# A change to a kernel

A Trainium2 kernel in raw Bass. Each change is traced through the code before it is run; then its result is given, and at the end why.

## The inputs

The reference program's inputs, by name, type and shape:

~~~text
x: float32 [16, 56, 128]
ctx_1024: float32 [16, 1500, 128]
mask_BxSxS2_if1: int32 [16, 56, 1500]
g_xattn: float32 [1]
g_ffn: float32 [1]
L0_xattn_qw: float32 [128, 128]
L0_xattn_qb: float32 [128]
L0_xattn_kw: float32 [128, 128]
L0_xattn_kb: float32 [128]
L0_xattn_vw: float32 [128, 128]
L0_xattn_vb: float32 [128]
L0_xattn_ow: float32 [128, 128]
L0_xattn_ob: float32 [128]
L0_ffn_gate_w: float32 [128, 8]
L0_ffn_bias: float32 [8]
L0_ffn_up_w: float32 [8, 128, 512]
L0_ffn_up_b: float32 [8, 512]
L0_ffn_down_w: float32 [8, 512, 128]
L0_ffn_down_b: float32 [8, 128]
L0_ffn_sw_up: float32 [128, 512]
L0_ffn_sb_up: float32 [512]
L0_ffn_sw_down: float32 [512, 128]
L0_ffn_sb_down: float32 [128]
~~~

## The kernel

This version passes the check below. Parts that the changes do not touch are left out, as marked.

~~~python
from contextlib import ExitStack
import numpy as np
import concourse.bass as bass
from concourse import mybir
ALU = mybir.AluOpType
ACT = mybir.ActivationFunctionType
F32 = mybir.dt.float32
F16 = mybir.dt.float16
I32 = mybir.dt.int32
AX = mybir.AxisListType
P = 128
B, S, D, H = 16, 56, 128, 16
DH = D // H
NK = 1500
HK = NK // 2
KT = 12
KLAST = NK - (KT - 1) * P
PAIRS = H // 2
# ... lines 19 to 22 left out
MROW = 64
ONEROW = 96
QSPLIT = ONEROW - MROW
NR = S + 1
ROWS = MROW + NR
NCH = 3
CH = 512
NB = 3
VW = DH + 1
CG = 4
CW = 32
# ... lines 34 to 36 left out
BIG = 32768.0
# ... lines 38 to 49 left out
def constants():
    row = np.arange(P)
    group, lane = row // CW, row % CW
    own = (lane[:, None] // VW == np.arange(HG)).astype(np.float32)
    first = group * CW
    den = np.stack([np.where(lane < HG * VW, first + lane // VW * VW, first), first])
    spread = (row[:, None, None] == den[None]).astype(np.float32)
    skip = np.insert(np.eye(S, dtype=np.float32), QSPLIT, 0.0, axis=0)
    mask_row = np.zeros((P, S), np.float32)
    for h in range(2):
        mask_row[MROW * h:MROW * h + NR] = skip
    halves = np.zeros((P, 2, S), np.float16)
    for h in range(2):
        halves[CW * h:CW * h + CW, h] = 1
        halves[MROW:MROW + NR, h] = skip.astype(np.float16) * np.float16(BIG)
    rank = np.tile(np.arange(E, 0, -1, dtype=np.float32), (P, TT))
    return {
        "c_f32": np.concatenate([np.eye(P, dtype=np.float32), spread.reshape(P, 2 * P), own], axis=1),
        "c_rows": mask_row,
        "c_ident_h": np.eye(QW, dtype=np.float16),
# ... lines 70 to 72 left out
def flamingo_kernel(nc, d, out):
    with ExitStack() as ctx:
        def sb(name, shape, dt=F32):
            return ctx.enter_context(nc.sbuf_tensor(name, shape, dt))
        def sem(name):
            return ctx.enter_context(nc.semaphore(name))
        c_f32 = sb("c_f32", [P, P + 2 * P + HG])
        ident = c_f32[:, 0:P]
        spread = c_f32[:, P:3 * P].rearrange("p (r m) -> p r m", r=2)
        own = c_f32[:, 3 * P:3 * P + HG]
# ... lines 83 to 93 stand in the diff
        warm = sb("warm", [P, 1])
        mask_raw = sb("mask_raw", [P, HK], I32)
        mask_abs = sb("mask_abs", [P, 1])
        any_row = sb("any_row", [P, S], F16)
        any_key = sb("any_key", [P, 2, S], F16)
        mask_add = sb("mask_add", [P, HK], F16)
# ... lines 100 to 105 stand in the diff
        qrs = sb("qrs", [P, NB, PAIRS, 2, S], F16)
        v_ext = sb("v_ext", [P, NB, KT, VPAD])
        own_pv = sb("own_pv", [P, HG, S])
        sums = sb("sums", [P, 2, S])
        max_part = sb("max_part", [QW, PAIRS, NCH])
        neg_max = sb("neg_max", [QW, PAIRS], F16)
        probs = sb("probs", [P, 4, HQ])
# ... lines 113 to 130 left out
        lnT = xnT = ctxT[:, NB - 1, 0:TOK]
        q_hi, q_lo = [probs[:, x, 0:TOK // 2].bitcast(F16) for x in range(2)]
# ... lines 133 to 139 left out
        spent = [keys[:, u, :, :].rearrange("p a k -> p (a k)") for u in range(NB)]
# ... lines 141 to 145 left out
        down_b = k_raw[0:1, 0:NE * D]
        bias_p, bias_lo = k_hi[0:2, 0:NE * D], k_lo[0:1, 0:NE * D]
        hid_raw = [probs[:, i, :] for i in range(3)]
        ring = ctx.enter_context(nc.psum_tensor("ring", [P, 3, 512], F32))
        st = ctx.enter_context(nc.psum_tensor("st", [P, 2, 2, 512], F32))
        pv = ctx.enter_context(nc.psum_tensor("pv", [P, 512], F32))
        pv_own = pv[:, 0:HG * S].rearrange("p (i q) -> p i q", i=HG)
        pv_last = pv[:, HG * S:(HG + 1) * S]
# ... lines 154 to 160 stand in the diff
        k_made k_raw_stored k_hi_made k_lo_made v_made v_stored
        scored max_read max_merged max_turned max_copied
        st_made exps_done pv_done masked pv_read sums_done spread_made recip_done attn_stored
        ffn_consts bias_loaded bias_scaled bias_hi_done bias_lo_done bias_moved
        gates_tanh projected x1_done ffn_stats ffn_step ffn_ln_done xn_turned xn_copied
        gate_made score_raw score_done route_step route_done
# ... lines 167 to 170 left out
        ctx_loaded = [sem(f"s_ctx_loaded{u}") for u in range(NB)]
        mask_placed = [sem(f"s_mask_placed{u}") for u in range(NB)]
        keys_placed = [sem(f"s_keys_placed{u}") for u in range(NB)]
        up_loaded = [sem(f"s_up_loaded{u}") for u in range(2)]
        down_loaded = [sem(f"s_down_loaded{u}") for u in range(2)]
        block = ctx.enter_context(nc.Block())
        def turn(k, u):
            return k - u + 2
        def buf(b, off):
# ... lines 180 to 185 stand in the diff
            return not isinstance(k, int) or 0 <= k + off < B
        def tile_keys(j):
            return P if j < KT - 1 else KLAST
        def chunk(c):
            return slice(c * CH, min((c + 1) * CH, NK))
        def width(c):
# ... lines 192 to 195 left out
        S_STEPS = [[m for m, place in enumerate(S_ORDER) if place[0] == j] for j in range(KT)]
        SCORES = PAIRS * NCH
        K_STEPS, ANY_STEP, V_STEPS, ATTN_STEP, TURN_STEP = (0, 1, 2), 3, (4, 5, 6), 8, 11
        NORM_STEP, RECIP_STEP = 1, 8
        def sp_load_ctx(sp, k, u):
            sp.dma_start(ctxT[:, u, :], d["ctx"][bass.ds(k, 1), :, :].rearrange("b d k -> d (b k)"))\
                .then_inc(ctx_loaded[u], 16)
# ... lines 203 to 208 stand in the diff
                sp.wait_ge(s["v_made"], NCH * (k + 1))
# ... lines 210 to 226 stand in the diff
                        .then_inc(keys_placed[w], 16)
        def pe_k(pe, b, c):
            k, u, t = b
            w = buf(b, 2)
            if c == 0:
                pe.wait_ge(ctx_loaded[w], 16 * (lap(b, 2) + 1))
                if has(k, -2):
                    pe.wait_ge(s["recip_done"], k - 1)
                elif not known(k, 0):
                    pe.wait_ge(s["v_stored"], NCH * (k + 1))
                elif not known(k, -1):
                    pe.wait_ge(s["any_done"], 1)
            elif not known(k, -1):
                pe.wait_ge(s["k_raw_stored"], NCH * (k + 1) + c)
            nc.tensor.matmul((first_k[c] if known(k, -1) else misc)[:, 0:width(c)], w_qkv[:, 1, :], ctxT[:, w, chunk(c)],
                             start=True, stop=True).then_inc(s["k_made"], 1)
        def pe_any(pe, b):
            k, u, t = b
            if not known(k, -1):
                pe.wait_ge(s["k_raw_stored"], NCH * (k + 2))
            pe.wait_ge(s["any_row_done"], k + 3)
            nc.tensor.matmul(misc[:, 0:S], ones_h[:, :], any_row[:, :], start=True, stop=True)\
                .then_inc(s["any_spread"], 1)
        def pe_attn(pe, b):
            k, u, t = b
            if has(k, 1):
                pe.wait_ge(s["v_stored"], NCH * (k + 2))
# ... lines 254 to 260 left out
        def pe_v(pe, b, c, half):
            k, u, t = b
            if c == 0 and not half:
                if has(k, 2):
# ... lines 265 to 267 left out
            elif not half:
                pe.wait_ge(s["v_stored"], NCH * (k + 1) + c)
            for i in range(2 * half, 2 * half + 2):
                j = 4 * c + i
                m = tile_keys(j)
                mm = nc.tensor.matmul(misc[0:m, i * P:(i + 1) * P], ctxT[:, buf(b, 1), j * P:j * P + m],
                                      w_qkv[:, 2, :], start=True, stop=True)
            if half:
                mm.then_inc(s["v_made"], 1)
        def pe_score(pe, b, m):
            k, u, t = b
            w = buf(b, 1)
# ... lines 280 to 286 stand in the diff
            elif not known(k, 0):
                pe.wait_ge(s["max_copied"], k + 1)
            nc.tensor.matmul(ring[0:QW, m % 2, 0:width(c)], qrs[0:ROWS, w, p, :, :].rearrange("r h q -> r (h q)"),
                             keys[0:ROWS, w, p, chunk(c)], start=True, stop=True).then_inc(s["scored"], 1)
        def pe_max_row(pe, b):
            k, u, t = b
            pe.wait_ge(s["max_merged"], k + 2)
            for p in range(PAIRS):
                mm = nc.tensor.matmul(ring[ONEROW:ONEROW + 1, p // 4, QW * (p % 4):QW * (p % 4 + 1)],
                                      neg_max[:, p:p + 1], ident_h[:, :], start=True, stop=True)
            mm.then_inc(s["max_turned"], 1)
        def pe_scores_t(pe, b, j):
# ... lines 299 to 302 left out
            if j >= 2 or not known(k, 1):
                pe.wait_ge(s["exps_done"], KT * k + j - 1)
            for p in range(PAIRS):
                mm = nc.tensor.matmul(st[0:m, j % 2, p // 4, QW * (p % 4):QW * (p % 4 + 1)],
                                      keys[0:ROWS, u, p, j * P:j * P + m],
                                      qrs[0:ROWS, u, p, :, :].rearrange("r h q -> r (h q)"),
                                      start=True, stop=True)
            mm.then_inc(s["st_made"], 1)
        def pe_pv(pe, b, j):
            k, u, t = b
            m = tile_keys(j)
            pe.wait_ge(s["exps_done"], KT * k + j + 1)
            if j == 0:
                pe.wait_ge(s["v_stored"], NCH * (k + 1))
                if not known(k, 1):
                    pe.wait_ge(s["pv_read"], 2 * k)
            first = [(g, 0) for g in range(CG)] + [(g, 1) for g in range(CG)]
            for g, last in first if j == 0 else PV_ORDER:
                rows = slice(CW * g, CW * (g + 1))
                h, n = (WIDE + g, 1) if last else (HG * g, HG)
                mm = nc.tensor.matmul(pv[rows, last * HG * S:last * HG * S + n * S],
                                      v_ext[0:m, u, j, VW * h:VW * h + CW],
                                      probs[0:m, j % 4, S * h:S * (h + n)],
                                      start=(j == 0 and not last), stop=(j == KT - 1), skip_group_check=True)
# ... lines 327 to 329 left out
        def pe_pv_pair(pe, b, j):
            k, u, t = b
            if j % 2 and j > LAG and has(k, 0):
                for i in (j - LAG - 1, j - LAG):
                    pe_pv(pe, b, i)
            if j == LAG - 1 and has(k, -1):
                for i in range(KT - LAG, KT):
                    pe_pv(pe, (k - 1, buf(b, -1), None), i)
        def pe_slot(pe, b, j, x):
            if has(b[0], 1):
# ... lines 340 to 348 left out
            if (k, j) == (B - 1, 8):
                pe.wait_ge(s["max_copied"], B)
                pe_turn_xn(pe, GROUPS[0])
            if (k, j) == (B - 1, 9):
                pe_turn_xn(pe, GROUPS[1])
        def pe_unit(pe, b):
# ... lines 355 to 361 stand in the diff
                    pe_scores_t(pe, b, j)
                pe_slot(pe, b, j, 1)
                if k >= B - 2:
                    pe_ready_tiles(pe, k, j)
                if j == ANY_STEP and has(k, 2):
                    pe_any(pe, b)
                if j == ATTN_STEP and has(k, -1):
                    pe_attn(pe, b)
                if j in V_STEPS:
                    if has(k, 1):
                        pe_v(pe, b, V_STEPS.index(j), 0)
                    pe_slot(pe, b, j, 2)
                    if has(k, 1):
                        pe_v(pe, b, V_STEPS.index(j), 1)
                pe_slot(pe, b, j, 3)
                pe_pv_pair(pe, b, j)
                pe_slot(pe, b, j, 4)
                if j == TURN_STEP and has(k, 1):
                    pe_max_row(pe, b)
# ... lines 381 to 388 stand in the diff
            k, u, t = b
            act.wait_ge(s["v_made"], NCH * (k + 1) + c + 1)
            if not known(k, 2):
                act.wait_ge(s["pv_done"], KT * (k - 1))
            src = misc[:, :].rearrange("p (i h w) -> p i h w", i=4, w=DH)
            dst = v_ext[:, buf(b, 1), 4 * c:4 * c + 4, 0:H * VW].rearrange("p i (h w) -> p i h w", w=VW)
            full = 4 if c < NCH - 1 else 3
            op = nc.scalar.activation(dst[:, 0:full, :, 1:VW], src[:, 0:full, :, :], ACT.Copy)
            if c == NCH - 1:
                op = nc.scalar.activation(dst[0:KLAST, 3, :, 1:VW], src[0:KLAST, 3, :, :], ACT.Copy)
            op.then_inc(s["v_stored"], 1)
        def act_max_row(act, b):
            k, u, t = b
            act.wait_ge(s["max_turned"], k + 2)
            nc.scalar.activation(qrs[ONEROW:ONEROW + 1, buf(b, 1), :, :, :]
                                 .rearrange("r (x p) h q -> r x (p h q)", x=2),
                                 ring[ONEROW:ONEROW + 1, 0:2, 0:4 * QW], ACT.Copy).then_inc(s["max_copied"], 1)
        def act_exp(act, b, j):
            k, u, t = b
            m = tile_keys(j)
            act.wait_ge(s["st_made"], KT * k + j + 1)
            if j >= 4 or not known(k, 1):
                act.wait_ge(s["pv_done"], KT * k + j - 3)
            nc.scalar.activation(probs[0:m, j % 4, :].rearrange("p (h c) -> p h c", h=2),
                                 st[0:m, j % 2, :, 0:HQ // 2], ACT.Exp).then_inc(s["exps_done"], 1)
        def act_unit(act, b):
            k, u, t = b
            for j in range(KT):
                if j in K_STEPS and has(k, 2):
                    act_k(act, b, K_STEPS.index(j))
                if has(k, 0):
                    act_exp(act, b, j)
                if j in V_STEPS and has(k, 1):
                    act_v(act, b, V_STEPS.index(j))
                if j == TURN_STEP and has(k, 1):
                    act_max_row(act, b)
# ... lines 425 to 433 stand in the diff
            dve.wait_ge(s["mask_abs_done"], k + 3)
            if not known(k, -1):
                dve.wait_ge(s["any_spread"], k + 2)
            nc.vector.tensor_scalar(any_row[:, :], c_rows[:, :], mask_abs[:, 0:1], 0.0,
                                    ALU.mult, ALU.is_gt).then_inc(s["any_row_done"], 1)
        def dve_any(dve, b):
            k, u, t = b
            dve.wait_ge(s["any_spread"], k + 3)
            if not known(k, -1):
                dve.wait_ge(s["qrs_made"], k + 2)
            nc.vector.scalar_tensor_tensor(out=any_key[:, :, :], in0=misc[:, 0:S].unsqueeze(1).to_broadcast([P, 2, S]),
                                           scalar=1.0, in1=halves[:, :, :], op0=ALU.min,
                                           op1=ALU.mult).then_inc(s["any_done"], 1)
        def dve_max(dve, b, m):
            k, u, t = b
            c, p = divmod(m, PAIRS)
            dve.wait_ge(s["scored"], SCORES * (k + 1) + m + 1)
            nc.vector.tensor_reduce(max_part[:, p, c:c + 1], ring[0:QW, m % 2, 0:width(c)], AX.X,
                                    ALU.max).then_inc(s["max_read"], 1)
        def dve_merge_max(dve, b):
            k, u, t = b
            dve.wait_ge(s["max_read"], SCORES * (k + 2))
            if not known(k, 0):
                dve.wait_ge(s["max_turned"], k + 1)
            nc.vector.tensor_reduce(neg_max[:, :], max_part[:, :, :], AX.X, ALU.max,
                                    negate=True).then_inc(s["max_merged"], 1)
        def dve_norm(dve, b):
            k, u, t = b
            dve.wait_ge(s["pv_done"], KT * k)
            if not known(k, 2):
                dve.wait_ge(s["attn_stored"], k - 1)
            nc.vector.tensor_tensor(own_pv[:, :, :], pv_own, own.unsqueeze(2).to_broadcast([P, HG, S]),
                                    ALU.mult).then_inc(s["pv_read"], 1)
            nc.vector.tensor_copy(sums[:, 1, :], pv_last).then_inc(s["pv_read"], 1)
            dve.wait_ge(s["pv_read"], 2 * k)
            nc.vector.tensor_reduce(sums[:, 0, :], own_pv[:, :, :].rearrange("p i q -> p q i"), AX.X,
                                    ALU.add).then_inc(s["sums_done"], 1)
# ... lines 471 to 486 left out
        def dve_unit(dve, b):
            k, u, t = b
            if known(k, 0):
                dve_mask(dve, b)
            for j in range(KT):
                if j == ANY_STEP and has(k, 1):
                    dve_max(dve, b, S_STEPS[j][0])
                if j == ANY_STEP and has(k, 2):
                    dve_any(dve, b)
                for m in S_STEPS[j][j == ANY_STEP:] if has(k, 1) else ():
                    dve_max(dve, b, m)
                if j == NORM_STEP and has(k, -1):
# ... lines 499 to 501 left out
                if j == RECIP_STEP and has(k, -1):
                    dve_recip(dve, b)
                if j == TURN_STEP - 1 and has(k, 1):
                    dve_merge_max(dve, b)
            if has(k, 3):
                dve_mask(dve, (k + 1, buf(b, 1), lap(b, 1)))
# ... lines 508 to 511 left out
        def pool_keys(pool, b, c):
            k, u, t = b
            pool.wait_ge(s["k_raw_stored"], NCH * (k + 1) + c + 1)
            if c == 0 and not known(k, -1):
                pool.wait_ge(keys_placed[buf(b, 1)], 64 * (lap(b, 1) + 1))
            nc.gpsimd.tensor_tensor(k_hi[:, chunk(c)], k_raw[:, chunk(c)], zero[:, :].to_broadcast([P, width(c)]),
                                    ALU.add).then_inc(s["k_hi_made"], 1)
            pool.wait_ge(s["k_hi_made"], NCH * (k + 2) + c + 1)
            nc.gpsimd.tensor_tensor(k_lo[:, chunk(c)], k_raw[:, chunk(c)], k_hi[:, chunk(c)],
                                    ALU.subtract).then_inc(s["k_lo_made"], 1)
        def pool_queries(pool, b):
            k, u, t = b
            pool.wait_ge(s["any_done"], k + 3)
            if not known(k, 1):
                pool.wait_ge(s["st_made"], KT * k)
            nc.gpsimd.tensor_tensor(qrs[0:ROWS, buf(b, 2), :, :, :],
                                    queries[:, :, k + 2:k + 3, :].to_broadcast([ROWS, PAIRS, 2, S]),
                                    any_key[0:ROWS, :, :].unsqueeze(1).to_broadcast([ROWS, PAIRS, 2, S]),
                                    ALU.mult).then_inc(s["qrs_made"], 1)
        def pool_attn(pool, b):
            k, u, t = b
            pool.wait_ge(s["recip_done"], k)
            nc.gpsimd.tensor_tensor(attn[:, :, bass.ds((k - 1) * S, S)], sums[:, :, :], recip[:, :, :],
                                    ALU.mult).then_inc(s["attn_stored"], 1)
        def pool_unit(pool, b):
            k, u, t = b
            if has(k, 2):
                for c in range(NCH):
# ... lines 540 to 548 left out
            if has(k, -1):
                pool_attn(pool, b)
        FIRST = (-2, -2 % NB, -2 // NB)
        def units(eng, unit, setup={}, first=-1):
            for k in range(first, B):
                if k in setup:
                    setup[k]()
                unit(eng, (k, k % NB, k // NB))
# ... lines 557 to 583 left out
        def dve_x1(dve, g, mix):
# ... lines 585 to 588 left out
            nc.vector.scalar_tensor_tensor(out=x_tok[:, t0:t1, :].rearrange("p t d -> p (t d)"),
                                           in0=mix, scalar=tanh_g[:, 0:1],
                                           in1=x_tok[:, t0:t1, :].rearrange("p t d -> p (t d)"), op0=ALU.mult,
                                           op1=ALU.add).then_inc(s["x1_done"], 1)
# ... lines 593 to 598 left out
        def dve_x1_norm(dve, t0, t1, steps):
            v, y, z = ln_var_eps[:, t0:t1], ln_rstd[:, t0:t1], ln_tmp[:, t0:t1]
            dve.wait_ge(s["ffn_stats"], 2 * t1)
            nc.vector.tensor_scalar(v, ln_mv[:, t0:t1, 1:2].rearrange("p t o -> p (t o)"), EPS, None,
                                    ALU.add).then_inc(s["ffn_step"], 1)
            dve.wait_ge(s["ffn_step"], steps + 1)
            nc.vector.tensor_scalar(z.bitcast(I32), v.bitcast(I32), 1, None,
                                    ALU.logical_shift_right).then_inc(s["ffn_step"], 1)
            dve.wait_ge(s["ffn_step"], steps + 2)
            nc.vector.tensor_scalar(y.bitcast(I32), z.bitcast(I32), -1.0, RSQRT_SEED, ALU.mult,
                                    ALU.add).then_inc(s["ffn_step"], 1)
            for i in range(3):
                dve.wait_ge(s["ffn_step"], steps + 3 * i + 3)
                nc.vector.scalar_tensor_tensor(out=z, in0=y, scalar=-0.5, in1=y, op0=ALU.mult,
                                               op1=ALU.mult).then_inc(s["ffn_step"], 1)
                dve.wait_ge(s["ffn_step"], steps + 3 * i + 4)
                nc.vector.tensor_tensor(z, z, v, ALU.mult).then_inc(s["ffn_step"], 1)
                dve.wait_ge(s["ffn_step"], steps + 3 * i + 5)
                nc.vector.scalar_tensor_tensor(out=y, in0=z, scalar=1.5, in1=y, op0=ALU.add,
                                               op1=ALU.mult).then_inc(s["ffn_step"], 1)
            dve.wait_ge(s["ffn_step"], steps + NORM_OPS)
            for t in range(t0, t1):
                nc.vector.tensor_scalar(xn[:, t, :], x_tok[:, t, :], ln_mv[:, t, 0:1], ln_rstd[:, t:t + 1],
                                        ALU.subtract, ALU.mult).then_inc(s["ffn_ln_done"], 1)
# ... lines 623 to 639 left out
        def pool_split(pool, e):
            up, down = up_w[:, e % 2, :], down_w[:, e % 2, :, :].rearrange("p c h -> p (c h)")
            if e == 0:
                pool.wait_ge(s["st_made"], KT * (B - 2))
            if e == HELD:
                pool.wait_ge(s["st_made"], KT * (B - 1))
            pool.wait_ge(up_loaded[e % 2], 16 * (e // 2 + 1))
            nc.gpsimd.tensor_scalar(up, up, W_SCALE, None, ALU.mult).then_inc(s["up_scaled"], 1)
            pool.wait_ge(down_loaded[e % 2], 16 * (e // 2 + 1))
            nc.gpsimd.tensor_scalar(down, down, W_SCALE, None, ALU.mult).then_inc(s["down_scaled"], 1)
            pool.wait_ge(s["up_scaled"], e + 1)
            nc.gpsimd.tensor_tensor(split_w[e][:, 0, 0, :], up, zero[:, :].to_broadcast([P, HID]),
                                    ALU.add).then_inc(s["up_hi_split"], 1)
            pool.wait_ge(s["down_scaled"], e + 1)
            nc.gpsimd.tensor_tensor(split_w[e][:, 1, 0, :], down, zero[:, :].to_broadcast([P, HID]),
                                    ALU.add).then_inc(s["down_hi_split"], 1)
# ... lines 656 to 661 left out
        def pool_bias(pool):
            pool.wait_ge(s["bias_loaded"], 16)
            nc.gpsimd.tensor_scalar(down_b, down_b, W_SCALE, None, ALU.mult).then_inc(s["bias_scaled"], 1)
            pool.wait_ge(s["bias_scaled"], 1)
            pool.wait_ge(keys_placed[(B - 1) % NB], 64 * ((B - 1) // NB + 1))
            nc.gpsimd.tensor_tensor(bias_p[0:1, :], down_b, zero[0:1, :].to_broadcast([1, NE * D]),
                                    ALU.add).then_inc(s["bias_hi_done"], 1)
# ... lines 669 to 702 left out
        def act_hid_hi(act, n):
# ... lines 704 to 707 left out
            nc.scalar.activation(hid[:, n % HR, 0, cols], hid_raw[n % 3][:, cols], ACT.Copy)\
# ... lines 709 to 739 left out
        def dve_combine(dve, e):
# ... lines 741 to 743 left out
            for h in range(2):
                if e == 0:
                    op = nc.vector.tensor_scalar(acc[:, TILES[h][0]:TILES[h][-1] + 1, :].rearrange("p t d -> p (t d)"),
                                                 down_banks[0][h][:, 0:P * len(TILES[h])], 1 / W_SCALE, None, ALU.mult)
                for i, t in enumerate(TILES[h] if e else ()):
                    op = nc.vector.scalar_tensor_tensor(out=acc[:, t, :], in0=down_banks[e % 2][h][:, P * i:P * (i + 1)],
                                                        scalar=route[:, e, t:t + 1], in1=acc[:, t, :],
                                                        op0=ALU.mult, op1=ALU.add)
            op.then_inc(s["combined"], 1)
        def dve_layer_norm(dve, stats, var, normed_tiles):
# ... lines 754 to 759 left out
            nc.vector.tensor_scalar(ln_rstd[:, :], ln_mv[:, :, 1:2].rearrange("p t o -> p (t o)"), EPS, None,
                                    ALU.add).then_inc(stats, 1)
# ... lines 762 to 764 left out
            for t in range(TT):
                nc.vector.tensor_scalar(xn[:, t, :], x_tok[:, t, :], ln_mv[:, t, 0:1], ln_rstd[:, t:t + 1],
                                        ALU.subtract, ALU.mult).then_inc(normed_tiles, 1)
        @block.sync
        def _(sp):
            sp.dma_start(x_tok[:, :, :], d["x"].rearrange("b q d -> (b q) d").rearrange("(t p) d -> p t d", p=P))\
                .then_inc(s["x_loaded"], 16)
# ... lines 772 to 783 stand in the diff
                                 (q_lo if r >= 2 else q_hi)[:, 2 * S:TOK]).then_inc(s["later_queries_placed"], 16)
                sp.dma_start(ow_rows[:, :, :], d["ow"]).then_inc(s["consts_loaded"], 16)
                sp.dma_start(o_bias[:, :], d["ob"].unsqueeze(0)).then_inc(s["consts_loaded"], 16)
            def load_third():
                sp_load_ctx(sp, 2, 2)
            def load_ffn():
                sp.dma_start(gate_w[:, :], d["gate_w"]).then_inc(s["ffn_consts"], 16)
                sp.dma_start(gate_b[:, :], d["gate_b"].unsqueeze(0).to_broadcast([P, E])).then_inc(s["ffn_consts"], 16)
                sp.dma_start(up_bias[:, :], d["up_b"]).then_inc(s["ffn_consts"], 16)
# ... lines 793 to 799 stand in the diff
            sp.dma_start(bias_p[1:2, :], bias_lo).then_inc(s["bias_moved"], 16)
            for e in range(2, NE):
                sp_expert(sp, e)
            x_out = out.rearrange("b q d -> (b q) d").rearrange("(t p) d -> p t d", p=P)
            for h in range(2):
                sp.wait_ge(s["out_ready"], h + 1)
                t0, t1 = TILES[h][0], TILES[h][-1] + 1
                sp.dma_start(x_out[:, t0:t1, :], x_tok[:, t0:t1, :]).then_inc(s["out_stored"], 16)
            sp.wait_ge(s["out_stored"], 32)
# ... lines 809 to 820 stand in the diff
            act.wait_ge(s["ln_stats"], 2 * TT + 1)
            nc.scalar.activation(ln_rstd[:, :], ln_rstd[:, :], ACT.Sqrt).then_inc(s["ln_var"], 1)
            act.wait_ge(s["warmed"], 1)
            nc.scalar.activation(warm[:, :], zero[:, :], ACT.Exp).then_inc(s["warmed"], 1)
            def first_k_hi(c):
                act.wait_ge(s["k_made"], c + 1)
                nc.scalar.activation(k_hi[:, chunk(c)], first_k[c][:, 0:width(c)], ACT.Identity,
                                     bias=k_bias).then_inc(s["k_hi_made"], 1)
            def copy_ln(h):
                w = P * len(TILES[h])
                act.wait_ge(s["ln_turned"], h + 1)
                nc.scalar.activation(lnT[:, 4 * P * h:4 * P * h + w], st[:, 0, h, 0:w],
                                     ACT.Copy).then_inc(s["ln_copied"], 1)
            def split_queries(h):
                cols = slice(HALF * h, HALF * h + HALF)
                act.wait_ge(s["q_scaled"], h + 1)
                nc.scalar.activation(q_hi[:, cols], q_raw[:, cols], ACT.Copy).then_inc(s["q_hi_done"], 1)
            act.wait_ge(s["qkv_loaded"], 32)
            copy_ln(0)
            for c in range(NCH):
                first_k_hi(c)
            split_queries(0)
            act.wait_ge(s["q_hi_done"], 1)
            for r in range(4):
                if r == 2:
                    copy_ln(1)
                    act.wait_ge(s["q_split"], 1)
# ... lines 848 to 853 stand in the diff
                act.wait_ge(s["ffn_consts"], 16 * NFFN)
                nc.scalar.activation(tanh_g[:, :], gates[:, :], ACT.Tanh).then_inc(s["gates_tanh"], 1)
            units(act, act_unit, {0: await_placed, B - 2: squash_gates})
            for n in range(ITEMS):
                act_gelu(act, n)
                act_hid_hi(act, n)
# ... lines 860 to 863 left out
        def _(pe):
# ... lines 865 to 873 left out
            pe.wait_ge(s["weights_loaded"], 32)
            pe.wait_ge(s["qkv_loaded"], 32)
            turn_ln(0)
            pe_k(pe, FIRST, 0)
            pe_k(pe, FIRST, 1)
            make_queries(0)
            pe_k(pe, FIRST, 2)
# ... lines 881 to 888 stand in the diff
                    mm = nc.tensor.matmul(pv[0:1, 0:D], v_bias[:, r:r + 1], ow_rows[:, r, :],
                                          start=(r == 0), stop=(r == 1))
# ... lines 891 to 897 stand in the diff
            pe_up(pe, 1)
            pe_attn(pe, (B, B % NB, B // NB))
            pe.wait_ge(s["ffn_consts"], 16 * NFFN)
            pe.wait_ge(s["xn_copied"], 2)
            pe.wait_ge(s["pv_read"], 2 * B)
            pe_gate(pe, range(0, 4))
# ... lines 904 to 906 left out
            for n in range(2, ITEMS + 2):
                if n < ITEMS:
                    pe_up(pe, n)
                pe_down(pe, n - 2)
                if n == 3:
                    pe.wait_ge(s["xn_split"], 2)
                    pe_turn_xn(pe, GROUPS[2])
                if n == HC + 1:
                    pe.wait_ge(s["xn_copied"], len(GROUPS))
# ... lines 916 to 922 stand in the diff
                .then_inc(s["v_cleared"], 1)
            dve.wait_ge(s["x_loaded"], 16)
            dve_layer_norm(dve, s["ln_stats"], s["ln_var"], s["ln_done"])
            def first_k_lo(c):
                dve.wait_ge(s["k_hi_made"], c + 1)
                nc.vector.scalar_tensor_tensor(out=k_lo[:, chunk(c)], in0=first_k[c][:, 0:width(c)], scalar=k_bias,
                                               in1=k_hi[:, chunk(c)], op0=ALU.add,
                                               op1=ALU.subtract).then_inc(s["k_lo_made"], 1)
            def scale_queries(h):
                dve.wait_ge(s["q_made"], h + 1)
                nc.vector.tensor_scalar(q_raw[:, HALF * h:HALF * h + HALF], st[:, 1, h, 0:HALF], q_bias,
                                        float(DH) ** -0.5, ALU.add, ALU.mult).then_inc(s["q_scaled"], 1)
            def split_queries(h):
                cols = slice(HALF * h, HALF * h + HALF)
                dve.wait_ge(s["q_hi_done"], h + 1)
                nc.vector.tensor_tensor(q_lo[:, cols], q_raw[:, cols], q_hi[:, cols],
# ... lines 939 to 945 stand in the diff
            first_k_lo(2)
            split_queries(0)
            dve.wait_ge(s["halves_loaded"], 16)
            dve_any(dve, FIRST)
            scale_queries(1)
            split_queries(1)
            def add_bias():
                dve.wait_ge(s["bias_folded"], 1)
                dve.wait_ge(s["consts_loaded"], 16 * NCONST)
                nc.vector.tensor_tensor(ow_rows[0:1, 0, :], pv[0:1, 0:D], o_bias[:, :],
                                        ALU.add).then_inc(s["bias_added"], 1)
            units(dve, dve_unit, {0: add_bias})
            last = (B, B % NB, B // NB)
# ... lines 959 to 961 left out
            nc.vector.tensor_tensor(attn[:, :, bass.ds((B - 1) * S, S)], sums[:, :, :], recip[:, :, :],
                                    ALU.mult).then_inc(s["attn_stored"], 1)
# ... lines 964 to 970 left out
            for n in range(2, SIGMOID_ITEM + 1):
                dve_hid_lo(dve, n)
                if n == SIGMOID_ITEM - 1:
                    dve.wait_ge(s["gate_made"], len(GROUPS))
                    nc.vector.tensor_tensor(score[:, :, :], gate_bank.rearrange("p (t e) -> p t e", e=E),
                                            gate_b[:, :].unsqueeze(1).to_broadcast([P, TT, E]),
                                            ALU.add).then_inc(s["score_raw"], 1)
# ... lines 978 to 983 left out
            def over_experts(v):
                return v.unsqueeze(2).to_broadcast([P, TT, E])
            rank3 = rank[:, :].rearrange("p (t e) -> p t e", e=E)
            for r, chosen in enumerate((pick1, pick2)):
                then(nc.vector.tensor_reduce(topv[:, r, :], score[:, :, :], AX.X, ALU.max))
                then(nc.vector.tensor_tensor(tmp[:, :, :], score[:, :, :], over_experts(topv[:, r, :]), ALU.is_equal))
                then(nc.vector.tensor_tensor(tmp[:, :, :], tmp[:, :, :], rank3, ALU.mult))
                then(nc.vector.tensor_reduce(tmpv[:, :], tmp[:, :, :], AX.X, ALU.max))
                then(nc.vector.tensor_tensor(chosen[:, :, :], tmp[:, :, :], over_experts(tmpv[:, :]), ALU.is_equal))
                dve_hid_lo(dve, SIGMOID_ITEM + 1 + r)
                if r == 0:
                    then(nc.vector.scalar_tensor_tensor(out=score[:, :, :], in0=chosen[:, :, :], scalar=-4.0,
                                                        in1=score[:, :, :], op0=ALU.mult, op1=ALU.add))
            then(nc.vector.scalar_tensor_tensor(out=tmpv[:, :], in0=topv[:, 0, :], scalar=1e-6, in1=topv[:, 1, :],
                                                op0=ALU.add, op1=ALU.add))
# ... lines 999 to 1001 left out
            for r, chosen in enumerate((pick1, pick2)):
                then(nc.vector.scalar_tensor_tensor(out=topv[:, r, :], in0=topv[:, r, :], scalar=1 / W_SCALE,
                                                    in1=tmpv[:, :], op0=ALU.mult, op1=ALU.mult))
                then(nc.vector.tensor_tensor(chosen[:, :, :], chosen[:, :, :], over_experts(topv[:, r, :]), ALU.mult))
            nc.vector.tensor_tensor(route[:, 1:NE, :].rearrange("p e t -> p t e"), pick1[:, :, :], pick2[:, :, :],
                                    ALU.add).then_inc(s["route_done"], 1)
# ... lines 1008 to 1016 left out
            nc.vector.tensor_reduce(tmpv[:, :], acc[:, :, :], AX.X, ALU.max,
                                    apply_absolute_value=True).then_inc(s["out_step"], 1)
            dve.wait_ge(s["out_step"], 1)
            nc.vector.tensor_scalar(tmpv[:, :], tmpv[:, :], 0.1, 1e-6, ALU.mult, ALU.add).then_inc(s["out_step"], 1)
# ... lines 1021 to 1023 left out
            nc.vector.tensor_scalar(tmpv[:, :], tmpv[:, :], tanh_g[:, 1:2], 0.1, ALU.mult,
                                    ALU.mult).then_inc(s["out_step"], 1)
            dve.wait_ge(s["out_step"], 4)
            for h in range(2):
                for t in TILES[h]:
                    op = nc.vector.scalar_tensor_tensor(out=x_tok[:, t, :], in0=acc[:, t, :],
                                                        scalar=tmpv[:, t:t + 1], in1=x_tok[:, t, :],
                                                        op0=ALU.mult, op1=ALU.add)
                op.then_inc(s["out_ready"], 1)
        @block.gpsimd
        def _(pool):
# ... lines 1035 to 1042 stand in the diff
                pool_split(pool, e)
_INS = {
    "x": "x", "ob": "L0_xattn_ob", "gate_w": "L0_ffn_gate_w", "gate_b": "L0_ffn_bias",
}
def kernel(**inputs):
    import concourse.bacc as _bacc
    from concourse.bass_utils import run_bass_kernel_spmd as _run
    arrays = {k: np.ascontiguousarray(inputs[v]) for k, v in _INS.items()}
# ... lines 1051 to 1057 stand in the diff
    half, lane8, pair = m // 64, m // PAIRS % DH, m % PAIRS
    perm = (2 * pair + half) * DH + lane8
    arrays["qkv"] = np.ascontiguousarray(np.stack(
        [np.asarray(inputs["L0_xattn_qw"]).T[:, perm], np.asarray(inputs["L0_xattn_kw"]).T[:, perm],
         np.asarray(inputs["L0_xattn_vw"]).T], axis=1))
    feature = np.arange(D)
    head, lane = feature // DH, feature % DH
    wide = head < WIDE
# ... lines 1066 to 1072 stand in the diff
    arrays["biases"][:, 4] = np.asarray(inputs["g_xattn"])
    arrays["biases"][:, 5] = np.asarray(inputs["g_ffn"])
    for k, routed, shared in (("up_w", "L0_ffn_up_w", "L0_ffn_sw_up"), ("up_b", "L0_ffn_up_b", "L0_ffn_sb_up"),
                              ("down_w", "L0_ffn_down_w", "L0_ffn_sw_down"),
                              ("down_b", "L0_ffn_down_b", "L0_ffn_sb_down")):
        arrays[k] = np.concatenate([np.asarray(inputs[shared])[None], np.asarray(inputs[routed])])
    arrays["up_b"] = np.ascontiguousarray(arrays["up_b"].reshape(NE * HC, P).T)
    arrays.update(constants())
    nc = _bacc.Bacc("TRN2", target_bir_lowering=False, num_devices=1)
    feeds, aps = {}, {}
    for k, a in arrays.items():
# ... lines 1084 to 1089 left out
~~~

## The check

Each version is built for the chip and then run in the instruction-level simulator with its race detector on. The run must end, and the outputs must be finite and agree with the reference within bounds. A version can fail by a data race, a semaphore race, a deadlock, NaN or inf, wrong values, a read of memory that it has not written, or a refusal by the build. The simulator fills memory that was never written with NaN and refuses most reads of bytes that still belong to an earlier tile.

## Change 1, to the kernel above

~~~diff
--- before.py
+++ after.py
@@ -83,11 +83,11 @@
         c_rows = sb("c_rows", [P, S])
         ident_h = sb("ident_h", [QW, QW], F16)
         ones_h = sb("ones_h", [P, P], F16)
-        ones_row = sb("ones_row", [1, NK], F16)
         rank = sb("rank", [P, TT * E])
         w_qkv = sb("w_qkv", [P, 3, D])
-        biases = sb("biases", [P, 6])
+        biases = sb("biases", [P, 7])
         q_bias, k_bias, v_bias, gates = biases[:, 0:1], biases[:, 1:2], biases[:, 2:4], biases[:, 4:6]
+        mask_scale = biases[:, 6:7]
         tanh_g = sb("tanh_g", [P, 2])
         queries = sb("queries", [ROWS, PAIRS, B, S], F16)
         halves = sb("halves", [P, 2, S], F16)
@@ -100,6 +100,7 @@
         ctxT = sb("ctxT", [P, NB, NK])
         k_raw = sb("k_raw", [P, NK])
         zero = sb("zero", [P, 1])
+        first_mask = k_raw[MROW:ROWS, :].bitcast(I32)
         k_hi = sb("k_hi", [P, NK], F16)
         k_lo = sb("k_lo", [P, NK], F16)
         keys = sb("keys", [P, NB, PAIRS, NK], F16)
@@ -154,7 +155,7 @@
         misc = ring[:, 2, :]
         first_k = [ring[:, 0, :], ring[:, 1, :], pv[:, :]]
         names = """
-        x_loaded mask_loaded qkv_loaded weights_loaded consts_loaded halves_loaded ones_set ones_placed
+        x_loaded mask_loaded qkv_loaded weights_loaded consts_loaded halves_loaded ones_set rows_spread rows_copied abs_cleared
         ln_stats ln_var ln_done ln_turned ln_copied q_made q_scaled q_hi_done q_split zero_set query_ones_set
         queries_placed later_queries_placed v_padded v_cleared warmed bias_folded bias_added
         mask_abs_done any_row_done any_spread any_done mask_ready qrs_made
@@ -180,6 +181,8 @@
             return (b[1] + off) % NB
         def lap(b, off):
             return b[2] + (b[1] + off) // NB
+        def masks_placed(b, off):
+            return 32 * (lap(b, off) + (buf(b, off) > 0))
         def known(k, below):
             return isinstance(k, int) and k < below
         def has(k, off):
@@ -203,6 +206,19 @@
         def sp_load_mask(sp, k):
             sp.dma_start(mask_raw[:, :], d["mask"][bass.ds(k, 1), :, :].rearrange("b q k -> q (b k)"))\
                 .then_inc(s["mask_loaded"], 16)
+        def sp_place_mask(sp, b):
+            k, u, t = b
+            w = buf(b, 2)
+            sp.wait_ge(s["mask_ready"], k + 3)
+            sp.wait_ge(s["mask_abs_done"], k + 3)
+            if has(k, 3):
+                sp_load_mask(sp, k + 3)
+            if not known(k, 1):
+                sp.wait_ge(s["st_made"], KT * k)
+            for h in range(2):
+                sp.dma_start(keys[MROW:ROWS, w, :, h * HK:(h + 1) * HK],
+                             mask_add[MROW * h:MROW * h + NR, :].unsqueeze(1)
+                             .to_broadcast([NR, PAIRS, HK])).then_inc(mask_placed[w], 16)
         def sp_unit(sp, b):
             k, u, t = b
             if has(k, 3) and not known(k, 0):
@@ -210,17 +226,8 @@
                 sp_load_ctx(sp, k + 3, u)
             if has(k, 2):
                 w = buf(b, 2)
-                sp.wait_ge(s["mask_ready"], k + 3)
-                sp.wait_ge(s["mask_abs_done"], k + 3)
-                if has(k, 3) and not known(k, -1):
-                    sp_load_mask(sp, k + 3)
-                if not known(k, 1):
-                    sp.wait_ge(s["st_made"], KT * k)
-                for h in range(2):
-                    for r0, r1 in ((0, QSPLIT), (QSPLIT + 1, NR)):
-                        sp.dma_start(keys[MROW + r0:MROW + r1, w, :, h * HK:(h + 1) * HK],
-                                     mask_add[MROW * h + r0:MROW * h + r1, :].unsqueeze(1)
-                                     .to_broadcast([r1 - r0, PAIRS, HK])).then_inc(mask_placed[w], 16)
+                if not known(k, -1):
+                    sp_place_mask(sp, b)
                 sp.wait_ge(s["k_lo_made"], NCH * (k + 3))
                 for r in range(4):
                     sp.dma_start(keys[r:MROW:4, w, :, :], (k_lo if r % 2 else k_hi)[:, :])\
@@ -280,7 +287,11 @@
             c, p = divmod(m, PAIRS)
             if m == 0:
                 pe.wait_ge(s["qrs_made"], k + 2)
-                pe.wait_ge(mask_placed[w], 64 * (lap(b, 1) + 1))
+                if known(k, 0):
+                    pe.wait_ge(s["rows_spread"], 1)
+                    pe.wait_ge(s["rows_copied"], 1)
+                else:
+                    pe.wait_ge(mask_placed[w], masks_placed(b, 1))
                 pe.wait_ge(keys_placed[w], 64 * (lap(b, 1) + 1))
             if m >= 2:
                 pe.wait_ge(s["max_read"], SCORES * (k + 1) + m - 1)
@@ -355,7 +366,7 @@
             k, u, t = b
             for j in range(KT):
                 if j in K_STEPS:
-                    if has(k, 2):
+                    if has(k, 2) and not known(k, 0):
                         pe_k(pe, b, K_STEPS.index(j))
                     pe_slot(pe, b, j, 0)
                 if has(k, 0):
@@ -381,8 +392,9 @@
         def act_k(act, b, c):
             k, u, t = b
             act.wait_ge(s["k_made"], NCH * (k + 2) + c + 1)
-            if not known(k, -1):
-                act.wait_ge(s["k_lo_made"], NCH * (k + 1) + c + 1)
+            act.wait_ge(s["k_lo_made"], NCH * (k + 1) + c + 1)
+            if known(k, 0):
+                act.wait_ge(s["mask_abs_done"], 1)
             nc.scalar.activation(k_raw[:, chunk(c)], misc[:, 0:width(c)], ACT.Identity,
                                  bias=k_bias).then_inc(s["k_raw_stored"], 1)
         def act_v(act, b, c):
@@ -425,9 +437,9 @@
         def dve_mask(dve, b):
             k, u, t = b
             dve.wait_ge(s["mask_loaded"], 16 * (k + 3))
-            if not known(k, -1):
-                dve.wait_ge(mask_placed[buf(b, 1)], 64 * (lap(b, 1) + 1))
-            nc.vector.tensor_scalar(mask_add[:, :], mask_raw[:, :], 0.0, -BIG,
+            if not known(k, 0):
+                dve.wait_ge(mask_placed[buf(b, 1)], masks_placed(b, 1))
+            nc.vector.tensor_scalar(mask_add[:, :], mask_raw[:, :], 0.0, mask_scale,
                                     ALU.is_equal, ALU.mult).then_inc(s["mask_ready"], 1)
             nc.vector.tensor_reduce(mask_abs[:, :], mask_raw[:, :], AX.X, ALU.max, apply_absolute_value=True)\
                 .then_inc(s["mask_abs_done"], 1)
@@ -772,12 +784,11 @@
             sp_load_ctx(sp, 0, 0)
             sp.dma_start(halves[:, :, :], d["c_halves"]).then_inc(s["halves_loaded"], 16)
             sp.dma_start(c_rows[:, :], d["c_rows"]).then_inc(s["consts_loaded"], 16)
-            sp.wait_ge(s["ones_set"], 2)
-            sp.dma_start(keys[ONEROW:ONEROW + 1, :, :, :].rearrange("r u p k -> r (u p) k"),
-                         ones_row[:, :].unsqueeze(1).to_broadcast([1, NB * PAIRS, NK])).then_inc(s["ones_placed"], 16)
             def load_second():
+                sp.wait_ge(s["mask_loaded"], 16)
                 sp_load_ctx(sp, 1, 1)
                 sp_load_mask(sp, 1)
+            def place_queries():
                 sp.wait_ge(s["q_split"], 2)
                 for r in range(4):
                     sp.dma_start(queries[r:MROW:4, :, 2:B, :].rearrange("i p b q -> i p (b q)"),
@@ -793,7 +804,7 @@
                 sp.dma_start(rank[:, :], d["c_rank"]).then_inc(s["ffn_consts"], 16)
                 for e in range(2):
                     sp_expert(sp, e)
-            units(sp, sp_unit, {-1: load_second, 0: load_third, 2: load_ffn}, first=-2)
+            units(sp, sp_unit, {-2: load_second, -1: place_queries, 0: load_third, 2: load_ffn}, first=-2)
             sp.wait_ge(s["k_lo_made"], NCH * B)
             sp.dma_start(down_b, d["down_b"].rearrange("e h -> (e h)").unsqueeze(0)).then_inc(s["bias_loaded"], 16)
             sp.wait_ge(s["bias_lo_done"], 1)
@@ -809,12 +820,13 @@
         NFFN = 4
         SIGMOID_ITEM = HC + 3
         NCONST = 3
+        SPREAD = 6
         @block.scalar
         def _(act):
             nc.scalar.dma_start(w_qkv[:, :, :], d["qkv"]).then_inc(s["qkv_loaded"], 16)
             nc.scalar.dma_start(biases[:, :], d["biases"]).then_inc(s["qkv_loaded"], 16)
             nc.scalar.dma_start(c_f32[:, :], d["c_f32"]).then_inc(s["weights_loaded"], 16)
-            nc.scalar.dma_start(mask_raw[:, :], d["mask"][0, :, :]).then_inc(s["mask_loaded"], 16)
+            nc.scalar.dma_start(first_mask, d["first_mask"]).then_inc(s["mask_loaded"], 16)
             nc.scalar.dma_start(ident_h[:, :], d["c_ident_h"]).then_inc(s["weights_loaded"], 16)
             act.wait_ge(s["zero_set"], 1)
             nc.scalar.activation(warm[:, :], zero[:, :], ACT.Sqrt).then_inc(s["warmed"], 1)
@@ -848,6 +860,10 @@
                 nc.scalar.dma_start(queries[r:MROW:4, :, 0:2, :].rearrange("i p b q -> i p (b q)"),
                                     (q_lo if r >= 2 else q_hi)[:, 0:2 * S]).then_inc(s["queries_placed"], 16)
             split_queries(1)
+            act.wait_ge(s["mask_ready"], 1)
+            nc.scalar.activation(keys[MROW:ROWS, 0, SPREAD:PAIRS, :],
+                                 keys[MROW:ROWS, 0, 0:1, :].to_broadcast([NR, PAIRS - SPREAD, NK]),
+                                 ACT.Copy).then_inc(s["rows_copied"], 1)
             def await_placed():
                 act.wait_ge(s["later_queries_placed"], 64)
             def squash_gates():
@@ -881,8 +897,9 @@
             turn_ln(1)
             make_queries(1)
             pe_any(pe, FIRST)
-            def await_ones():
-                pe.wait_ge(s["ones_placed"], 16)
+            def second_k():
+                for c in range(NCH):
+                    pe_k(pe, (-1, -1 % NB, -1 // NB), c)
             def fold_bias():
                 pe.wait_ge(s["consts_loaded"], 16 * NCONST)
                 for r in range(2):
@@ -891,7 +908,7 @@
                 mm.then_inc(s["bias_folded"], 1)
                 pe.wait_ge(s["q_scaled"], 2)
                 pe.wait_ge(s["bias_added"], 1)
-            units(pe, pe_unit, {-1: await_ones, 0: fold_bias})
+            units(pe, pe_unit, {-1: second_k, 0: fold_bias})
             for j in range(KT - LAG, KT):
                 pe_pv(pe, (B - 1, (B - 1) % NB, None), j)
             pe_up(pe, 0)
@@ -916,7 +933,7 @@
                     pe_gate(pe, GROUPS[2])
         @block.vector
         def _(dve):
-            nc.vector.memset(ones_row[:, :], 1.0).then_inc(s["ones_set"], 1)
+            nc.vector.memset(mask_abs[:, :], 0.0).then_inc(s["abs_cleared"], 1)
             nc.vector.memset(ones_h[:, :], 1.0).then_inc(s["ones_set"], 1)
             nc.vector.memset(v_ext[:, :, :, H * VW:VPAD], 0.0).then_inc(s["v_padded"], 1)
             nc.vector.memset(v_ext[:, :, :, 0:H * VW].rearrange("p u j (h w) -> p (u j) h w", w=VW)[:, :, :, 0:1], 1.0)\
@@ -939,7 +956,15 @@
                                         ALU.subtract).then_inc(s["q_split"], 1)
             dve.wait_ge(s["qkv_loaded"], 32)
             dve.wait_ge(s["consts_loaded"], 16)
-            dve_mask(dve, FIRST)
+            dve.wait_ge(s["mask_loaded"], 16)
+            nc.vector.tensor_scalar(keys[MROW:ROWS, 0, 0, :], first_mask, 0.0, mask_scale[MROW:ROWS, :],
+                                    ALU.is_equal, ALU.mult).then_inc(s["mask_ready"], 1)
+            dve.wait_ge(s["abs_cleared"], 1)
+            nc.vector.tensor_reduce(mask_abs[MROW:ROWS, :], first_mask, AX.X, ALU.max, apply_absolute_value=True)\
+                .then_inc(s["mask_abs_done"], 1)
+            dve.wait_ge(s["mask_abs_done"], 1)
+            nc.vector.tensor_scalar(any_row[:, :], c_rows[:, :], mask_abs[:, 0:1], 0.0,
+                                    ALU.mult, ALU.is_gt).then_inc(s["any_row_done"], 1)
             for c in range(2):
                 first_k_lo(c)
             scale_queries(0)
@@ -1035,8 +1060,14 @@
             nc.gpsimd.memset(zero[:, :], 0.0).then_inc(s["zero_set"], 1)
             pool.wait_ge(s["zero_set"], 1)
             nc.gpsimd.memset(queries[MROW:ROWS, :, :, :], 1.0).then_inc(s["query_ones_set"], 1)
+            pool.wait_ge(s["query_ones_set"], 1)
+            pool.wait_ge(s["mask_ready"], 1)
+            nc.gpsimd.tensor_tensor(keys[MROW:ROWS, 0, 1:SPREAD, :],
+                                    keys[MROW:ROWS, 0, 0:1, :].to_broadcast([NR, SPREAD - 1, NK]),
+                                    zero[MROW:ROWS, :].unsqueeze(2).to_broadcast([NR, SPREAD - 1, NK]),
+                                    ALU.add).then_inc(s["rows_spread"], 1)
+            pool.wait_ge(s["rows_spread"], 1)
             pool.wait_ge(s["queries_placed"], 64)
-            pool.wait_ge(s["query_ones_set"], 1)
             pool_queries(pool, FIRST)
             units(pool, pool_unit)
             for e in range(2, NE):
@@ -1051,7 +1082,9 @@
     arrays["ctx"] = np.ascontiguousarray(np.asarray(inputs["ctx_1024"]).transpose(0, 2, 1))
     mask = np.asarray(inputs["mask_BxSxS2_if1"]).reshape(B, S, 2, HK)
     arrays["mask"] = np.ones((B, P, HK), np.int32)
+    arrays["first_mask"] = np.insert(np.asarray(inputs["mask_BxSxS2_if1"])[0], QSPLIT, 0, axis=0)
     for h in range(2):
+        arrays["mask"][:, MROW * h + QSPLIT] = 0
         arrays["mask"][:, MROW * h:MROW * h + QSPLIT] = mask[:, 0:QSPLIT, h]
         arrays["mask"][:, MROW * h + QSPLIT + 1:MROW * h + NR] = mask[:, QSPLIT:S, h]
     m = np.arange(D)
@@ -1066,7 +1099,8 @@
     place = (np.where(wide, CW * (head // HG) + VW * (head % HG), CW * (head - WIDE)) + 1 + lane, np.where(wide, 0, 1))
     arrays["ow"] = np.zeros((P, 2, D), np.float32)
     arrays["ow"][place] = np.asarray(inputs["L0_xattn_ow"]).T
-    arrays["biases"] = np.zeros((P, 6), np.float32)
+    arrays["biases"] = np.zeros((P, 7), np.float32)
+    arrays["biases"][:, 6] = np.where(m % MROW == QSPLIT, 1.0, -BIG)
     arrays["biases"][:, 0] = np.asarray(inputs["L0_xattn_qb"])[perm]
     arrays["biases"][:, 1] = np.asarray(inputs["L0_xattn_kb"])[perm]
     arrays["biases"][place[0], 2 + place[1]] = np.asarray(inputs["L0_xattn_vb"])
~~~

### Trace

**Step 1, inventory.**
- `ones_row` goes, `biases` widens to 7, `mask_scale = biases[:, 6:7]`.
- `first_mask` is an int32 view of `k_raw[64:121]` (ROWS = 64 + 57).
- Names: `ones_placed` leaves; `rows_spread`, `rows_copied`, `abs_cleared` arrive.
- `masks_placed(b, off)` counts 32 per placement, with nothing for batch 0.
- `sp_place_mask` does two 57-row DMAs and is skipped at k = -2.
- `pe_score` waits on `rows_spread`/`rows_copied` at k = -1.
- `pe_k` for k = -1 moves to `second_k`.
- `act_k` gains a `mask_abs_done` wait.
- `dve_mask` uses `mask_scale`, with its placed wait from k = 0.
- The ones DMA goes, and `load_second` moves to setup -2.
- ACT loads `first_mask` and copies pairs 6-7. DVE makes pair 0, Pool makes pairs 1-5.
- The host builds `first_mask`, a zero mask at row 32, and bias column 6.

**Step 2, is the ones row right?** Keys row 96 must be 1.0, since `qrs[ONEROW]` carries the maximum. The host sets mask partitions 32 and 96 to 0, and `np.where(m % MROW == QSPLIT, 1.0, -BIG)` gives scale 1.0 at exactly 32 and 96. So `is_equal` gives 1, times 1.0 is 1. For h = 0, source partition 32 lands on keys row 64+32 = 96; for h = 1, source 96 lands there too. Batch 0 uses `np.insert(..., QSPLIT, 0, axis=0)`, shape [57, 1500], so its row 32 is partition 96, also scale 1.0. All three buffers receive the row with each placement. The other rows keep -32768 or -0, as before.

**Step 3, any-row data.** For batch 0, `mask_abs` is zeroed on all partitions, and 64..120 are then reduced over all 1500 columns behind `dve.wait_ge(s["abs_cleared"], 1)`. Partitions 0..63 give 0 × c_rows = 0, so the ones matmul counts 1 instead of up to 2. `op0=ALU.min` with 1.0 removes that difference. Partition 96 has abs 0 and `c_rows` 0, and partitions 121..127 are zeroed. The read of `mask_abs` follows `mask_abs_done` ≥ 1, which the Vector read-after-write requires.

**Step 4, who owns k_raw early?** The DMA fills `k_raw[64:121]`; DVE waits `mask_loaded` ≥ 16 before both reads. The next writer is `act_k` at k = -1. ACT has already passed `act.wait_ge(s["mask_ready"], 1)`, covering the tensor_scalar read, and `known(-1, 0)` adds `mask_abs_done` ≥ 1 for the reduction. Could another early tensor share k_raw? The alias lines 133 to 145 are partly left out. A `q_raw` alias would have raced with the old `act_k`, which followed only `any_done`, before DVE's second query split. Printed lines show only `down_b`, after `k_lo_made` ≥ 48. Nothing printed collides.

**Step 5, mask_loaded counting.** ACT's DMA brings 16. SP issues the mask 1 load only after `sp.wait_ge(s["mask_loaded"], 16)`, so no partial sum of two transfers can meet DVE's 16. At k = -1 `dve_mask` waits 32. SP loads mask 2 in `sp_place_mask` at k = -1, after `mask_ready` ≥ 2 and `mask_abs_done` ≥ 2, so `mask_raw` has been read; its wait value is 48. A middle trip, k = 5, loads mask 8 after both reach 8, the count for batch 7. The last load is k = 12, mask 15.

**Step 6, mask_placed counting.** k = -1 places batch 1 in buffer 1: value 32. `dve_mask(0)` waits buffer 1 ≥ 32*(0+1) = 32. `dve_mask(1)` waits buffer 2 ≥ 32. `dve_mask(2)` waits buffer 0, lap 1: 32*(1+0) = 32, batch 3 being the first DMA placement there. `pe_score` at k = 2 wants the same 32; at k = 14, batch 15, buffer 0, lap 5, 160 = placements of 3, 6, 9, 12, 15. `dve_mask(-1)` needs no wait, because batch 0 never used `mask_add`. Its `any_row` overwrite has `any_spread` ≥ 1.

**Step 7, first key rows.** DVE writes pair 0, ranges 64..120. Pool reads it after `mask_ready` ≥ 1 and writes pairs 1..5; ACT writes pairs 6..7 after the same wait. Their inputs and outputs are disjoint. `zero[MROW:ROWS, :].unsqueeze(2)` is [57,1,1], broadcast to [57,5,1500]; `zero_set` was waited. All operands are SBUF, start at partition 64 and have three dims, legal on each engine. PE's scores wait for `rows_spread` and `rows_copied`, and each of these follows pair 0. The lower rows are disjoint and covered by `keys_placed[0]` ≥ 64.

**Step 8, does the hoisted pe_k jam?** For (-1, 2, -1), w = 1 and `lap` = 0, so `ctx_loaded[1]` ≥ 16, issued in SP's setup -2. c = 0 waits `any_done` ≥ 1, so misc has been read by DVE. c = 1 waits `k_raw_stored` ≥ 1 and c = 2 waits ≥ 2. ACT reaches `act_k` after the copy, which needs only DVE's early mask; its values are `k_made` ≥ 4, 5, 6 and `k_lo_made` ≥ 1, 2, 3, the latter all from the first batch. ACT's `q_scaled` ≥ 2 comes from `make_queries(1)`, before `second_k` on PE. `pe_unit` skips k = -1 through `not known(k, 0)` and resumes at k = 0, so no chunk is doubled. `pe_any` at -1 still waits `k_raw_stored` ≥ 3.

**Step 9, SP order.** Setup -2 loads ctx 1 earlier than before, into `ctxT[:, 1]`. Printed startup aliases use buffer 2. An alias of normalized tokens or raw queries on buffer 1 would already have raced with the old load, which only followed `k_lo_made` ≥ 3. At k = -2 SP then waits `k_lo_made` ≥ 3, from DVE alone. `place_queries` waits `q_split` ≥ 2, and DVE reaches it without needing SP's later work. Pool needs `queries_placed`, issued by ACT before its `mask_ready` wait. No cycle appears.

**Step 10, ones_set.** It now reaches 1. The one printed wait for 2 is removed. PE's `ones_h` read follows `any_row_done`, incremented by a later DVE instruction, exactly four waits downstream on DVE. Lines 865 to 873 are left out, so a hidden wait for 2 cannot be excluded. Correction on the phrase "four waits": the number does not matter; that `any_row_done` is incremented by a later DVE instruction does.

**Step 11, space and dtype.** `ones_row` frees 3000 bytes per partition and 4 are added. Two net semaphores are added, which the Trainium skill's 256 per core appears to allow. `first_mask` is not cast to int32 on the host, unlike `arrays["mask"]`. HWDGE cannot cast (DMA page), so a non-int32 input would matter; the list of inputs gives int32.

**Step 12, weighing.** No printed fault remains. The residual risks are a hidden alias of `k_raw` and a hidden `ones_set` wait. The riskiest new access is the int32 view in `k_raw`, closed by `act.wait_ge(s["mask_abs_done"], 1)` with ACT's earlier `mask_ready` wait. The forecast is a pass.

Verdict before the run: it passes the check (chance of passing: 86 in 100).

### Result

The version passed the check.

## Why change 1 passed

A near version failed with a semaphore race:

~~~text
SemaphoreRace: Pool (I-9090) waits for semaphore $107 s_rows_spread >= 1, which can be met by Pool (I-9087) (incremented it to 1) and also by Activation (I-340) (incremented it to 2): on hardware the wait may pass after either.
~~~

From that version to this one:

~~~diff
--- before.py
+++ after.py
@@ -156,5 +156,5 @@
         first_k = [ring[:, 0, :], ring[:, 1, :], pv[:, :]]
         names = """
-        x_loaded mask_loaded qkv_loaded weights_loaded consts_loaded halves_loaded ones_set rows_spread abs_cleared
+        x_loaded mask_loaded qkv_loaded weights_loaded consts_loaded halves_loaded ones_set rows_spread rows_copied abs_cleared
         ln_stats ln_var ln_done ln_turned ln_copied q_made q_scaled q_hi_done q_split zero_set query_ones_set
         queries_placed later_queries_placed v_padded v_cleared warmed bias_folded bias_added
@@ -289,5 +289,6 @@
                 pe.wait_ge(s["qrs_made"], k + 2)
                 if known(k, 0):
-                    pe.wait_ge(s["rows_spread"], 2)
+                    pe.wait_ge(s["rows_spread"], 1)
+                    pe.wait_ge(s["rows_copied"], 1)
                 else:
                     pe.wait_ge(mask_placed[w], masks_placed(b, 1))
@@ -863,5 +864,5 @@
             nc.scalar.activation(keys[MROW:ROWS, 0, SPREAD:PAIRS, :],
                                  keys[MROW:ROWS, 0, 0:1, :].to_broadcast([NR, PAIRS - SPREAD, NK]),
-                                 ACT.Copy).then_inc(s["rows_spread"], 1)
+                                 ACT.Copy).then_inc(s["rows_copied"], 1)
             def await_placed():
                 act.wait_ge(s["later_queries_placed"], 64)
~~~

Batch 0's key rows are built by two engines after DVE writes pair 0. Pool fills pairs 1 to 5 and ScalarE copies pairs 6 and 7. Pool then waits on its own work with `pool.wait_ge(s["rows_spread"], 1)`, and this is where the change could most easily have broken.

In the near version the ScalarE copy also ended in `.then_inc(s["rows_spread"], 1)`, and PE waited for 2. PE's wait needs both increments, so it is exact. Pool's wait for 1 is not. The message names Pool I-9087 and Activation I-340 as two increments that can meet the wait of Pool I-9090. The engines are ordered only after `mask_ready`, not against each other, so ScalarE could finish first and release Pool before its own spread had completed.

The passing version gives ScalarE `.then_inc(s["rows_copied"], 1)`. `rows_spread` then has a single increment, from Pool. PE waits for `rows_spread` and `rows_copied` at 1 each, so both writers are still covered before the first scores. The rule comes from the message: a wait must not be satisfiable by either of two unordered increments.

On a chip. No chip run of this version is shown, and a pass in the simulator leaves that open.

The trace in hindsight. The forecast was right, but no step tested the deciding place. Step 7 closed PE's waits for both writers and passed over Pool's own wait on `rows_spread`, whose single incrementer is what keeps it sound.

Step 4 is false in "which followed only `any_done`": at k = -1 `known(k, -1)` is false, so the old `act_k` also waited for `k_lo_made` ≥ c + 1, and ACT had already waited for `q_scaled` ≥ 2 in `split_queries(1)`. Neither wait covers DVE's second query split, so the step's conclusion is unaffected.

Step 9 is false in "which only followed `k_lo_made` ≥ 3": SP had also waited for `ones_set` ≥ 2, `mask_ready` ≥ 1 and `mask_abs_done` ≥ 1.

Step 10 is false in "exactly four waits": the printed DVE code has at least six before `any_row_done`, on `x_loaded`, `qkv_loaded`, `consts_loaded`, `mask_loaded`, `abs_cleared` and `mask_abs_done`.

Steps 4, 8, 9 and 10 rested partly on left-out lines. The pass settles for the checker the doubts about a hidden `k_raw` alias and a hidden `ones_set` wait for 2.

To carry over. When a change splits work between two unordered engines, list every wait on each completion semaphore, including the producer's own wait, and check that a value below the total can be reached in only one way.
